# A change to a kernel

A Trainium2 kernel in raw Bass. Each change is traced through the code before it is run; then its result is given, and at the end why.

## The inputs

From the reference program:

~~~python
kernel_name = 'mk_conv_preact_d1_conv_nhwc512_r2_c3d0ce'
_drawn_inputs = setup_inputs
def setup_inputs(seed: int=0):
    np.random.seed(seed)
    _w = jnp.asarray
    def _rec_inputs():
        import jax
        import jax.numpy as jnp
        _gk = jax.random.key(seed)
        x = -0.0003957 + 1 * jax.random.normal(jax.random.fold_in(_gk, 1), (8, 56, 56, 256), jnp.float32)
        return x
    x = _rec_inputs()
    def _L0_conv_setup():
        import jax, jax.numpy as jnp
        import numpy as np
        DIM = 256
        HEADS = 8
        HEAD_DIM = DIM // HEADS
        N_WIN = 7
        TOPK = 4
        SCALE = DIM ** (-0.5)
        def _grid2seq(t, rs):
            B, C, H, W = t.shape
            rh, rw = (H // rs[0], W // rs[1])
            t = t.reshape(B, HEADS, HEAD_DIM, rh, rs[0], rw, rs[1])
            t = t.transpose(0, 1, 3, 5, 4, 6, 2)
            return (t.reshape(B, HEADS, rh * rw, rs[0] * rs[1], HEAD_DIM), rh, rw)
        def _seq2grid(t, rh, rw, rs):
            B, m, nreg, _, d = t.shape
            t = t.reshape(B, m, rh, rw, rs[0], rs[1], d)
            t = t.transpose(0, 1, 6, 2, 4, 3, 5)
            return t.reshape(B, m * d, rh * rs[0], rw * rs[1])
        key = jax.random.key(seed)
        ks = jax.random.split(key, 7)
        B, H, W = (8, 56, 56)
        x = jax.random.normal(ks[0], (B, H, W, DIM), dtype=jnp.float32)
        qkv_w = jax.random.normal(ks[1], (3 * DIM, DIM), dtype=jnp.float32) * DIM ** (-0.5)
        qkv_b = jnp.zeros((3 * DIM,), dtype=jnp.float32)
        lepe_w = jax.random.normal(ks[2], (DIM, 1, 3, 3), dtype=jnp.float32) * 0.1
        lepe_b = jnp.zeros((DIM,), dtype=jnp.float32)
        out_w = jax.random.normal(ks[3], (DIM, DIM), dtype=jnp.float32) * DIM ** (-0.5)
        out_b = jnp.zeros((DIM,), dtype=jnp.float32)
        return {'x': x, 'qkv_w': qkv_w, 'qkv_b': qkv_b, 'lepe_w': lepe_w, 'lepe_b': lepe_b, 'out_w': out_w, 'out_b': out_b}
    _L0_conv_all = _L0_conv_setup()
    _L0_conv_in = {k: v for k, v in _L0_conv_all.items() if k in ('qkv_w', 'qkv_b', 'lepe_w', 'lepe_b', 'out_w', 'out_b')}
    del _L0_conv_all
    return {'x': x, 'L0_conv_qkv_w': _L0_conv_in['qkv_w'], 'L0_conv_qkv_b': _L0_conv_in['qkv_b'], 'L0_conv_lepe_w': _L0_conv_in['lepe_w'], 'L0_conv_lepe_b': _L0_conv_in['lepe_b'], 'L0_conv_out_w': _L0_conv_in['out_w'], 'L0_conv_out_b': _L0_conv_in['out_b']}
def setup_inputs(seed=0):
    import zlib
    import numpy as np
    out = dict(_drawn_inputs(seed))
    spreads = {'L0_conv_qkv_b': (0.0, 0.1), 'L0_conv_lepe_b': (0.0, 0.1), 'L0_conv_out_b': (0.0, 0.1)}
    factors = {}
    for name, (base, spread) in spreads.items():
        noise = np.random.default_rng([zlib.crc32(name.encode()), seed]).standard_normal(out[name].shape)
        drawn = base * np.exp(spread * noise) if base else spread * noise
        out[name] = jnp.asarray(drawn.astype(out[name].dtype))
    for name, factor in factors.items():
        out[name] = (out[name] * factor).astype(out[name].dtype)
    return out
~~~

## The kernel

This version passes the check below.

~~~python
from contextlib import ExitStack
import concourse.bass as bass
from concourse import mybir
F32 = mybir.dt.float32
U32 = mybir.dt.uint32
I32 = mybir.dt.int32
ALU = mybir.AluOpType
ACT = mybir.ActivationFunctionType
AX = mybir.AxisListType
P = 128
NB, H, W, C = 8, 56, 56, 256
HEADS, HD = 8, 32
NWIN, TOPK = 7, 4
RS = H // NWIN
RT = RS * RS
NREG = NWIN * NWIN
ROW = RS * W
TOK = H * W
KC = C // P
HG = P // HD
PAIRS = HEADS // 2
KEYS = TOPK * RT
CH = KEYS // P
TT = 2 * W
NT = ROW // TT
PADW = W + 2
GROUP = C // 32
EPS = 1e-5
SCALE = C ** -0.5
TAPS = 9
IDX_BITS = 6
BY_DMA = (0, 1, 3)
BY_POOL = 2
SLOT = (0, 1, 0, 1, 0, 1, 2)
BACK = (3, 3, 2, 2, 2, 2, 7)
START = 2 * PAIRS + 1
def attention_kernel(nc, x, w_qkv, w_out, b_qkv, b_out, w_tap, b_tap, ident_d, group_d, out):
    x_rows = x.rearrange("g (j p) c -> g p j c", p=TT)
    out_rows = out.rearrange("g (j p) c -> g p j c", p=TT)
    x_img = x.rearrange("(b r) (j p) c -> b p (r j) c", b=NB, p=TT)
    with ExitStack() as ctx:
        def sb(name, shape, dt=F32):
            return ctx.enter_context(nc.sbuf_tensor(name, shape, dt))
        def sem(name):
            return ctx.enter_context(nc.semaphore(name))
        wqkv = sb("wqkv", [P, KC, 3 * C])
        wout = sb("wout", [P, KC, C])
        bqkv = sb("bqkv", [P, 3 * KC])
        bq_scaled = sb("bq_scaled", [P, KC])
        bout = sb("bout", [TT, C])
        taps = sb("taps", [P, KC, TAPS])
        btap = sb("btap", [P, KC])
        ident = sb("ident", [P, P])
        group = sb("group", [P, P])
        x_tok = sb("x_tok", [P, NWIN * NT * C])
        x_in = x_tok[0:TT, :].rearrange("p (t c) -> p t c", c=C)
        v_pad = x_tok[:, 0:KC * PADW * PADW].rearrange("p (k r c) -> p k r c", k=KC, r=PADW)
        xn = sb("xn", [P, KC, TOK])
        k_all = sb("k_all", [P, KC, TOK])
        v_tok = sb("v_tok", [RT, NREG, C])
        lepe = sb("lepe", [P, KC, TOK])
        q_blocks = sb("q_blocks", [P, KC, NWIN, HG, RT])
        o_row = sb("o_row", [P, KC, ROW])
        resid = sb("resid", [TT, NT, C])
        probs = sb("probs", [P, PAIRS, KEYS])
        v_row = probs[:, :, :].rearrange("p a b -> p (a b)")[:, 0:KC * ROW].rearrange("p (k t) -> p k t", k=KC)
        probs_t = sb("probs_t", [P, CH, HEADS * RT])
        k_sel = sb("k_sel", [P, len(set(SLOT)), KC, KEYS])
        v_sel = sb("v_sel", [P, len(set(SLOT)), CH, C])
        neg_max = sb("neg_max", [P, PAIRS])
        denom = sb("denom", [P, PAIRS])
        rdenom = sb("rdenom", [P, PAIRS])
        stats = sb("stats", [P, KC, NWIN, 6])
        mv = sb("mv", [P, KC, 2])
        dev = sb("dev", [P, KC])
        var2 = sb("var2", [P, KC])
        rstd = sb("rstd", [P, KC])
        neg_half = sb("neg_half", [P, KC])
        shift = sb("shift", [P, KC])
        x_sum = sb("x_sum", [P, KC, NREG])
        qk_mean = sb("qk_mean", [P, 2 * KC, NREG])
        affinity = sb("affinity", [NREG, NREG])
        top = sb("top", [NREG, 8])
        top_idx = sb("top_idx", [NREG, 8], U32)
        packed_idx = sb("packed_idx", [NREG, TOPK], I32)
        idx_row = sb("idx_row", [1, NREG], I32)
        bank = [ctx.enter_context(nc.psum_tensor(f"bank{i}", [P, 512], F32)) for i in range(8)]
        weights_in, x_in_done, idx_in = sem("weights_in"), sem("x_in_done"), sem("idx_in")
        v_sel_done = sem("v_sel_done")
        v_sel_in = [sem(f"v_sel_in{i}") for i in range(len(set(SLOT)))]
        resid_in, out_stored = sem("resid_in"), sem("out_stored")
        dve_self = sem("dve_self")
        setup_done, zeros_done = sem("setup_done"), sem("zeros_done")
        x_turned, x_evac, stats_done, mean_done, mean_taken, var_done = map(
            sem, ("x_turned", "x_evac", "stats_done", "mean_done", "mean_taken", "var_done"))
        var_ready, scale_ready, row_normed, region_sums = map(sem, ("var_ready", "scale_ready", "row_normed", "region_sums"))
        var_eps, rstd_ready = sem("var_eps"), sem("rstd_ready")
        v_proj, k_proj, v_evac, k_evac, v_turned, v_tok_evac, pad_clear, pad_evac = map(
            sem, ("v_proj", "k_proj", "v_evac", "k_evac", "v_turned", "v_tok_evac", "pad_clear", "pad_evac"))
        means_proj, means_evac, affinity_done, top_done, lepe_done = map(
            sem, ("means_proj", "means_evac", "affinity_done", "top_done", "lepe_done"))
        q_proj, q_evac_act, q_evac_dve = sem("q_proj"), sem("q_evac_act"), sem("q_evac_dve")
        k_sel_done, scores_done, max_done, exp_done, probs_done = map(
            sem, ("k_sel_done", "scores_done", "max_done", "exp_done", "probs_done"))
        probs_turned, probs_t_evac, attn_done, o_row_done, out_proj, out_evac, resid_ready = map(
            sem, ("probs_turned", "probs_t_evac", "attn_done", "o_row_done", "out_proj", "out_evac", "resid_ready"))
        def by_region(flat):
            return flat.rearrange("p (g r c) -> p r g c", g=NWIN, r=RS)
        def by_image(flat):
            return flat.rearrange("p (r g c) -> p r g c", r=RS, g=NWIN)
        def q_block(s, k, h):
            return q_blocks[s, k, :, h, :].rearrange("p g (r c) -> p r g c", r=RS)
        def slot_uses(g, rc):
            return g * SLOT.count(SLOT[rc]) + SLOT[:rc + 1].count(SLOT[rc])
        def before(r, rc):
            return r - BACK[rc] + 1
        N_WEIGHTS = 8
        def chosen(eng, rr, rc):
            word = eng.value_load(idx_row[0:1, bass.ds(rr * NWIN + rc, 1)])
            return [nc.s_assert_within((word >> (IDX_BITS * j)) & (2 ** IDX_BITS - 1), 0, NREG - 1,
                                       skip_runtime_bounds_check_because="max_index gives one of the 49 regions")
                    for j in range(TOPK)]
        def wait_alone(eng, semaphore, value):
            eng.wait_ge(semaphore, value)
            eng.wait_ge(weights_in, 16 * N_WEIGHTS)
        block = ctx.enter_context(nc.Block())
        @block.sync
        def _(sp):
            sp.dma_start(x_in, x_img[0]).then_inc(x_in_done, 16)
            sp.dma_start(ident[:], ident_d).then_inc(weights_in, 16)
            sp.dma_start(group[:], group_d).then_inc(weights_in, 16)
            sp.dma_start(wqkv[:], w_qkv.rearrange("(k p) o -> p k o", p=P)).then_inc(weights_in, 16)
            sp.dma_start(bqkv[:], b_qkv).then_inc(weights_in, 16)
            sp.dma_start(taps[:], w_tap).then_inc(weights_in, 16)
            sp.dma_start(btap[:], b_tap).then_inc(weights_in, 16)
            sp.dma_start(wout[:], w_out.rearrange("(k p) o -> p k o", p=P)).then_inc(weights_in, 16)
            sp.dma_start(bout[:], b_out).then_inc(weights_in, 16)
            sp.sem_inc(out_stored, START)
            def store_row(g):
                sp.wait_ge(out_evac, START + 2 * g + 2)
                sp.dma_start(out_rows[g], resid[:]).then_inc(out_stored, 16)
            def regions(b, rr, first):
                g = b * NWIN + rr
                for rc in range(NWIN):
                    r = g * NWIN + rc
                    reg = chosen(sp, rr, rc)
                    wait_alone(sp, attn_done, START + before(r, rc))
                    for j in BY_DMA:
                        half = RT * (j % 2)
                        sp.dma_start(v_sel[half:half + RT, SLOT[rc], j // 2, :],
                                     v_tok[:, bass.ds(reg[j], 1), :]).then_inc(v_sel_in[SLOT[rc]], 16)
                    if rc == 2 and not first:
                        store_row(g - 1)
                    if rc == 4:
                        sp.wait_ge(out_stored, START + 16 * g)
                        sp.dma_start(resid[:], x_rows[g]).then_inc(resid_in, 16)
            def image(b, last):
                sp.wait_ge(top_done, b + 1)
                sp.dma_start(idx_row[:], packed_idx[:, 0:1]).then_inc(idx_in, 16)
                wait_alone(sp, idx_in, 16 * (b + 1))
                wait_alone(sp, v_tok_evac, START + 4 * NWIN * (b + 1))
                regions(b, 0, True)
                if not last:
                    sp.wait_ge(lepe_done, NWIN * (b + 1))
                    sp.dma_start(x_in, x_img[b + 1]).then_inc(x_in_done, 16)
                with sp.Fori(1, NWIN) as rr:
                    regions(b, rr, False)
                store_row(b * NWIN + NWIN - 1)
            with sp.Fori(0, NB - 1) as b:
                image(b, False)
            image(NB - 1, True)
            sp.wait_ge(out_stored, START + 16 * NB * NWIN)
        @block.gpsimd
        def _(pool):
            pool.memset(neg_half[:], -0.5).then_inc(zeros_done, 1)
            pool.memset(q_blocks[:, :, :, :, :], 0.0).then_inc(zeros_done, 1)
            def add_bias(g):
                pool.wait_ge(resid_in, 16 * (g + 1))
                pool.tensor_tensor(resid[:], resid[:], bout[:, :].unsqueeze(1).to_broadcast([TT, NT, C]),
                                   ALU.add).then_inc(resid_ready, 1)
            def gather_keys(r, rc, reg):
                pool.wait_ge(scores_done, START + PAIRS * before(r, rc))
                for j in range(TOPK):
                    last = pool.tensor_copy(k_sel[:, SLOT[rc], :, RT * j:RT * (j + 1)],
                                            k_all[:, :, bass.ds(reg[j] * RT, RT)])
                last.then_inc(k_sel_done, 1)
            def gather_values(r, rc, reg):
                pool.wait_ge(attn_done, START + before(r, rc))
                pool.tensor_copy(v_sel[0:RT, SLOT[rc], 1, :],
                                 v_tok[:, bass.ds(reg[BY_POOL], 1), :].rearrange("p n c -> p (n c)")
                                 ).then_inc(v_sel_done, 1)
            def regions(b, rr):
                g = b * NWIN + rr
                reg = None
                for rc in range(NWIN):
                    reg, reg_before = chosen(pool, rr, rc), reg
                    gather_keys(g * NWIN + rc, rc, reg)
                    if rc:
                        gather_values(g * NWIN + rc - 1, rc - 1, reg_before)
                gather_values(g * NWIN + NWIN - 1, NWIN - 1, reg)
                add_bias(g)
            pool.sem_inc(pad_evac, START)
            pool.wait_ge(weights_in, 16 * N_WEIGHTS)
            with pool.Fori(0, NB) as b:
                pool.wait_ge(zeros_done, 2)
                pool.wait_ge(var_eps, b + 1)
                pool.tensor_tensor(rstd[:], var2[:], neg_half[:], ALU.pow).then_inc(rstd_ready, 1)
                wait_alone(pool, x_turned, KC * NWIN * (b + 1))
                pool.memset(v_pad[:, :, 0:PADW:PADW - 1, :], 0.0).then_inc(pad_clear, 1)
                pool.memset(v_pad[:, :, 1:PADW - 1, 0:PADW:PADW - 1], 0.0).then_inc(pad_clear, 1)
                with pool.Fori(0, NWIN) as rr:
                    pool.wait_ge(v_evac, START + KC * (b * NWIN + rr + 1))
                    for k in range(KC):
                        last = pool.tensor_copy(
                            v_pad[:, k, bass.ds(rr * RS + 1, RS), 1:1 + W].rearrange("p r (g c) -> p r g c", g=NWIN),
                            by_region(v_row[:, k, :]))
                    last.then_inc(pad_evac, 1)
                pool.wait_ge(idx_in, 16 * (b + 1))
                wait_alone(pool, k_evac, START + KC * NWIN * (b + 1))
                with pool.Fori(0, NWIN) as rr:
                    regions(b, rr)
        @block.scalar
        def _(act):
            act.wait_ge(weights_in, 16 * N_WEIGHTS)
            act.wait_ge(setup_done, 1)
            for s in (x_evac, v_evac, k_evac, v_tok_evac, probs_t_evac):
                act.sem_inc(s, START)
            def q_evac(g, k):
                act.wait_ge(q_proj, KC * g + k + 1)
                for h in range(HG // 2):
                    s = slice(HD * h, HD * (h + 1))
                    last = act.activation(q_block(s, k, h), by_image(bank[7][s, 0:ROW]), ACT.Identity,
                                          bias=bq_scaled[s, k:k + 1], scale=SCALE)
                last.then_inc(q_evac_act, 1)
            def probs_t_out(r, k):
                act.wait_ge(probs_turned, KC * r + k + 1)
                if k == 0:
                    act.wait_ge(attn_done, START + r)
                act.copy(probs_t[:, k, :], bank[4 + k][:, :]).then_inc(probs_t_evac, 1)
            def exp(r, p):
                act.wait_ge(max_done, PAIRS * r + p + 1)
                act.activation(probs[:, p, :], bank[p][:, 0:KEYS], ACT.Exp, bias=neg_max[:, p:p + 1],
                               accum_out=denom[:, p:p + 1]).then_inc(exp_done, 1)
            def regions(b, rr, last):
                g = b * NWIN + rr
                for rc in range(NWIN):
                    r = g * NWIN + rc
                    more = not (last and rc == NWIN - 1)
                    if more:
                        exp(r + 1, 0)
                    if rc == NWIN - 1 and not last:
                        q_evac(g + 1, 1)
                    if more:
                        exp(r + 1, 1)
                    probs_t_out(r, 0)
                    if rc == NWIN - 2 and not last:
                        q_evac(g + 1, 0)
                    probs_t_out(r, 1)
                    if more:
                        exp(r + 1, 2)
                        exp(r + 1, 3)
            with act.Fori(0, NB) as b:
                for t in range(NWIN):
                    for k in range(KC):
                        n = KC * t + k
                        act.wait_ge(x_turned, KC * NWIN * b + n + 1)
                        act.copy(xn[:, k, ROW * t:ROW * (t + 1)], bank[n % 4][:, 0:ROW]).then_inc(x_evac, 1)
                act.wait_ge(scale_ready, b + 1)
                with act.Fori(0, NWIN) as rr:
                    g = b * NWIN + rr
                    for k in range(KC):
                        act.activation(xn[:, k, bass.ds(rr * ROW, ROW)], xn[:, k, bass.ds(rr * ROW, ROW)], ACT.Identity,
                                       bias=shift[:, k:k + 1], scale=rstd[:, k:k + 1]).then_inc(row_normed, 1)
                    act.wait_ge(v_turned, START + 4 * g)
                    act.wait_ge(pad_evac, START + g)
                    for k in range(KC):
                        act.wait_ge(v_proj, KC * g + k + 1)
                        act.activation(by_region(v_row[:, k, :]), by_image(bank[2 + k][:, 0:ROW]), ACT.Identity,
                                       bias=bqkv[:, 2 * KC + k:2 * KC + k + 1]).then_inc(v_evac, 1)
                    for k in range(KC):
                        act.wait_ge(k_proj, KC * g + k + 1)
                        act.activation(by_region(k_all[:, k, bass.ds(rr * ROW, ROW)]), by_image(bank[k][:, 0:ROW]),
                                       ACT.Identity, bias=bqkv[:, KC + k:KC + k + 1]).then_inc(k_evac, 1)
                    for m in range(4):
                        act.wait_ge(v_turned, START + 4 * g + m + 1)
                        n = min(2, NWIN - 2 * m)
                        act.copy(v_tok[:, bass.ds(rr * NWIN + 2 * m, n), :],
                                 bank[4 + m][0:RT, 0:n * C].rearrange("p (n c) -> p n c", n=n)).then_inc(v_tok_evac, 1)
                act.wait_ge(means_proj, b + 1)
                for m in range(2 * KC):
                    act.activation(qk_mean[:, m, :], bank[0][:, NREG * m:NREG * (m + 1)], ACT.Identity,
                                   bias=bqkv[:, m:m + 1], scale=1.0 / RT).then_inc(means_evac, 1)
                for k in range(KC):
                    q_evac(b * NWIN, k)
                for p in range(PAIRS):
                    exp(b * NREG, p)
                with act.Fori(0, NWIN - 1) as rr:
                    regions(b, rr, False)
                regions(b, NWIN - 1, True)
        @block.vector
        def _(dve):
            own = [0]
            def settle(ins, base):
                own[0] += 1
                ins.then_inc(dve_self, 1)
                wait_alone(dve, dve_self, base + own[0])
            dve.wait_ge(weights_in, 16 * N_WEIGHTS)
            dve.tensor_scalar(bq_scaled[:], bqkv[:, 0:KC], SCALE, None, ALU.mult).then_inc(setup_done, 1)
            PER_REGION = PAIRS
            SELF_A2 = 2
            SELF_TOP = 5
            LEPE_ROW = KC * (TAPS - 1)
            IN_B = SELF_A2 + SELF_TOP + NWIN * LEPE_ROW
            PER_IMAGE = SELF_A2 + SELF_TOP + NWIN * LEPE_ROW + NREG * PER_REGION
            def lepe_row(base, rr):
                o = [lepe[:, k, bass.ds(rr * ROW, ROW)].rearrange("p (r c) -> p r c", c=W) for k in range(KC)]
                for t in range(TAPS):
                    for k in range(KC):
                        src = v_pad[:, k, bass.ds(rr * RS + t // 3, RS), t % 3:t % 3 + W]
                        if t == 0:
                            ins = dve.tensor_scalar(o[k], src, taps[:, k, 0:1], btap[:, k:k + 1], ALU.mult, ALU.add)
                        else:
                            dve.wait_ge(dve_self, base + KC * (t - 1) + k + 1)
                            ins = dve.scalar_tensor_tensor(o[k], src, taps[:, k, t:t + 1], o[k], ALU.mult, ALU.add)
                        if t < TAPS - 1:
                            ins.then_inc(dve_self, 1)
                        elif k == KC - 1:
                            ins.then_inc(lepe_done, 1)
            def sums_row(b, rr):
                dve.wait_ge(row_normed, KC * (b * NWIN + rr + 1))
                for k in range(KC):
                    ins = dve.tensor_reduce(
                        x_sum[:, k, bass.ds(rr * NWIN, NWIN)],
                        xn[:, k, bass.ds(rr * ROW, ROW)].rearrange("p (r g c) -> p g r c", r=RS, g=NWIN), AX.XY, ALU.add)
                ins.then_inc(region_sums, 1)
            for s in (out_evac, o_row_done):
                dve.sem_inc(s, START)
            def q_evac(g, k):
                dve.wait_ge(q_proj, KC * g + k + 1)
                for h in range(HG // 2, HG):
                    s = slice(HD * h, HD * (h + 1))
                    last = dve.tensor_scalar(q_block(s, k, h), by_image(bank[7][s, 0:ROW]), SCALE,
                                             bq_scaled[s, k:k + 1], ALU.mult, ALU.add)
                last.then_inc(q_evac_dve, 1)
            def out_half(g, m):
                if m == 0:
                    dve.wait_ge(resid_ready, g + 1)
                dve.wait_ge(out_proj, 2 * g + m + 1)
                dve.tensor_tensor(resid[:, 2 * m:2 * m + 2, :],
                                  bank[7][0:TT, :].rearrange("p (j c) -> p j c", j=2),
                                  resid[:, 2 * m:2 * m + 2, :], ALU.add).then_inc(out_evac, 1)
            def maximum(r, p):
                dve.wait_ge(scores_done, START + PAIRS * r + p + 1)
                dve.tensor_reduce(neg_max[:, p:p + 1], bank[p][:, 0:KEYS], AX.X, ALU.max,
                                  negate=True).then_inc(max_done, 1)
            def invert(r, p):
                dve.wait_ge(exp_done, PAIRS * r + p + 1)
                dve.reciprocal(rdenom[:, p:p + 1], denom[:, p:p + 1]).then_inc(dve_self, 1)
            def divide(p, base):
                dve.wait_ge(dve_self, base + p + 1)
                dve.tensor_scalar(probs[:, p, :], probs[:, p, :], rdenom[:, p:p + 1], None,
                                  ALU.mult).then_inc(probs_done, 1)
            def take_region(r, rr, rc):
                dve.wait_ge(attn_done, START + r + 1)
                cols = slice(RS * rc, RS * (rc + 1))
                dve.tensor_tensor(o_row[:, :, :].rearrange("p k (r c) -> p k r c", c=W)[:, :, :, cols],
                                  bank[6][:, 0:KC * RT].rearrange("p (k r c) -> p k r c", k=KC, r=RS),
                                  lepe[:, :, bass.ds(rr * ROW, ROW)].rearrange("p k (r c) -> p k r c", c=W)[:, :, :, cols],
                                  ALU.add).then_inc(o_row_done, 1)
            def normalized(r, p, base):
                invert(r, p)
                divide(p, base)
            def regions(b, rr, first, last):
                g = b * NWIN + rr
                for rc in range(NWIN):
                    r = g * NWIN + rc
                    base = b * PER_IMAGE + IN_B + (rr * NWIN + rc) * PER_REGION
                    more = not (last and rc == NWIN - 1)
                    if more:
                        maximum(r + 1, 0)
                    normalized(r, 2, base)
                    if rc == 1 and not first:
                        out_half(g - 1, 1)
                    if rc == NWIN - 1 and not last:
                        q_evac(g + 1, 1)
                    if more:
                        maximum(r + 1, 1)
                    normalized(r, 3, base)
                    if more:
                        normalized(r + 1, 0, base + PER_REGION)
                    if rc:
                        take_region(r - 1, rr, rc - 1)
                    elif not first:
                        take_region(r - 1, rr - 1, NWIN - 1)
                    if rc == NWIN - 2 and not last:
                        q_evac(g + 1, 0)
                    if more:
                        maximum(r + 1, 2)
                    if rc == 0 and not first:
                        out_half(g - 1, 0)
                    if more:
                        normalized(r + 1, 1, base + PER_REGION)
                        maximum(r + 1, 3)
            with dve.Fori(0, NB) as b:
                for t in range(NWIN):
                    for k in range(KC):
                        dve.wait_ge(x_evac, START + KC * NWIN * b + KC * t + k + 1)
                        last = dve.bn_stats(stats[:, k, t, :], xn[:, k, ROW * t:ROW * (t + 1)])
                last.then_inc(stats_done, 1)
                wait_alone(dve, stats_done, b + 1)
                own[0] = 0
                base = b * PER_IMAGE
                for k in range(KC):
                    last = dve.bn_aggr(mv[:, k, :], stats[:, k, :, :])
                last.then_inc(mean_done, 1)
                dve.wait_ge(mean_taken, b + 1)
                settle(dve.tensor_tensor(dev[:], mv[:, :, 0], bank[4][:, 0:KC], ALU.subtract), base)
                settle(dve.tensor_tensor(dev[:], dev[:], dev[:], ALU.mult), base)
                dve.tensor_tensor(var2[:], dev[:], mv[:, :, 1], ALU.add).then_inc(var_done, 1)
                dve.wait_ge(var_ready, b + 1)
                dve.tensor_scalar(var2[:], bank[5][:, 0:KC], EPS, None, ALU.add).then_inc(var_eps, 1)
                dve.wait_ge(rstd_ready, b + 1)
                dve.scalar_tensor_tensor(shift[:], bank[4][:, 0:KC], -1.0, rstd[:], ALU.mult,
                                         ALU.mult).then_inc(scale_ready, 1)
                sums_row(b, 0)
                wait_alone(dve, pad_clear, 2 * (b + 1))
                with dve.Fori(1, NWIN) as rr:
                    sums_row(b, rr)
                    dve.wait_ge(pad_evac, START + b * NWIN + rr + 1)
                    lepe_row(b * PER_IMAGE + SELF_A2 + (rr - 1) * LEPE_ROW, rr - 1)
                own[0] = SELF_A2 + (NWIN - 1) * LEPE_ROW
                dve.wait_ge(affinity_done, b + 1)
                settle(dve.tensor_copy(affinity[:], bank[6][0:NREG, 0:NREG]), base)
                settle(dve.max(top[:], affinity[:]), base)
                settle(dve.max_index(top_idx[:], top[:], affinity[:]), base)
                word = top_idx[:, TOPK - 1:TOPK]
                for j in range(TOPK - 2, -1, -1):
                    ins = dve.scalar_tensor_tensor(packed_idx[:, j:j + 1], word, float(2 ** IDX_BITS),
                                                   top_idx[:, j:j + 1], ALU.mult, ALU.add)
                    word = packed_idx[:, j:j + 1]
                    if j:
                        settle(ins, base)
                    else:
                        ins.then_inc(top_done, 1)
                lepe_row(base + SELF_A2 + SELF_TOP + (NWIN - 1) * LEPE_ROW, NWIN - 1)
                for k in range(KC):
                    q_evac(b * NWIN, k)
                for p in range(PAIRS):
                    maximum(b * NREG, p)
                for p in range(2):
                    normalized(b * NREG, p, base + IN_B)
                regions(b, 0, True, False)
                with dve.Fori(1, NWIN - 1) as rr:
                    regions(b, rr, False, False)
                regions(b, NWIN - 1, False, True)
                take_region(b * NREG + NREG - 1, NWIN - 1, NWIN - 1)
                for m in range(2):
                    out_half(b * NWIN + NWIN - 1, m)
        @block.tensor
        def _(pe):
            pe.wait_ge(weights_in, 16 * N_WEIGHTS)
            pe.wait_ge(zeros_done, 2)
            def project(dst, col, rr, done):
                for k in range(KC):
                    last = pe.matmul(dst[:, 0:ROW], wqkv[:, k, col:col + P], xn[:, k, bass.ds(rr * ROW, ROW)],
                                     start=(k == 0), stop=(k == KC - 1))
                last.then_inc(done, 1)
            for s in (scores_done, attn_done, v_turned):
                pe.sem_inc(s, START)
            def project_q(g, rr, k):
                if k:
                    pe.wait_ge(q_evac_act, KC * g + 1)
                    pe.wait_ge(q_evac_dve, KC * g + 1)
                else:
                    pe.wait_ge(out_evac, START + 2 * (g - 1))
                project(bank[7], P * k, rr, q_proj)
            def out_half(g, m):
                if m == 0:
                    pe.wait_ge(o_row_done, START + NWIN * (g + 1))
                pe.wait_ge(out_evac, START + 2 * g + m)
                for j in (2 * m, 2 * m + 1):
                    for k in range(KC):
                        last = pe.matmul(bank[7][0:TT, C * (j % 2):C * (j % 2 + 1)],
                                         o_row[:, k, TT * j:TT * (j + 1)], wout[:, k, :],
                                         start=(k == 0), stop=(k == KC - 1))
                last.then_inc(out_proj, 1)
            def scores(r, g, rc, p):
                k, h = divmod(2 * p, HG)
                if p == 0:
                    pe.wait_ge(k_sel_done, r + 1)
                if rc == 0 and h == 0:
                    pe.wait_ge(q_evac_act, KC * g + k + 1)
                    pe.wait_ge(q_evac_dve, KC * g + k + 1)
                pe.matmul(bank[p][:, 0:KEYS], q_blocks[:, k, rc, h:h + 2, :].rearrange("p h t -> p (h t)"),
                          k_sel[:, SLOT[rc], k, :], start=True, stop=True).then_inc(scores_done, 1)
            def turn_probs(r, p):
                k = p // 2
                if p % 2 == 0:
                    pe.wait_ge(probs_t_evac, START + KC * (r - 1) + k + 1)
                pe.wait_ge(probs_done, PAIRS * r + p + 1)
                for c in range(CH):
                    at = P * (CH * (p % 2) + c)
                    t = pe.transpose(bank[4 + k][:, at:at + P], probs[:, p, P * c:P * (c + 1)], ident[:])
                if p % 2:
                    t.then_inc(probs_turned, 1)
            def attend(g, r, rc):
                pe.wait_ge(v_sel_in[SLOT[rc]], 16 * len(BY_DMA) * slot_uses(g, rc))
                pe.wait_ge(v_sel_done, r + 1)
                pe.wait_ge(o_row_done, START + r)
                for k in range(KC):
                    pe.wait_ge(probs_t_evac, START + KC * r + k + 1)
                    for c in range(CH):
                        for h in range(HG):
                            head = HG * k + h
                            at = RT * (2 * CH * (h // 2) + 2 * c + h % 2)
                            last = pe.matmul(bank[6][HD * h:HD * (h + 1), RT * k:RT * (k + 1)],
                                             v_sel[:, SLOT[rc], c, HD * head:HD * (head + 1)],
                                             probs_t[:, k, at:at + RT],
                                             start=(c == 0), stop=(c == CH - 1))
                last.then_inc(attn_done, 1)
            def regions(b, rr, first, last):
                g = b * NWIN + rr
                for rc in range(NWIN):
                    r = g * NWIN + rc
                    for p in range(PAIRS):
                        turn_probs(r, p)
                        if rc + 1 < NWIN:
                            scores(r + 1, g, rc + 1, p)
                        elif not last:
                            scores(r + 1, g + 1, 0, p)
                        if p == 0 and rc == 1 and not first:
                            out_half(g - 1, 1)
                        if p == 0 and rc == NWIN - 1 and not last:
                            project_q(g + 1, rr + 1, 1)
                        if p == 1 and rc:
                            attend(g, r - 1, rc - 1)
                        elif p == 1 and not first:
                            attend(g - 1, r - 1, NWIN - 1)
                        if p == 1 and rc == NWIN - 2 and not last:
                            project_q(g + 1, rr + 1, 0)
                        if p == 2 and rc == 0 and not first:
                            out_half(g - 1, 0)
            with pe.Fori(0, NB) as b:
                pe.wait_ge(x_in_done, 16 * (b + 1))
                pe.wait_ge(out_evac, START + 2 * NWIN * b)
                for t in range(NWIN):
                    for k in range(KC):
                        n = KC * t + k
                        if n >= 4:
                            pe.wait_ge(x_evac, START + KC * NWIN * b + n - 3)
                        for j in range(NT):
                            last = pe.transpose(bank[n % 4][:, TT * j:TT * (j + 1)],
                                                x_in[:, NT * t + j, P * k:P * (k + 1)], ident[0:TT, 0:TT])
                        last.then_inc(x_turned, 1)
                pe.wait_ge(mean_done, b + 1)
                pe.matmul(bank[4][:, 0:KC], group[:], mv[:, :, 0], start=True, stop=True).then_inc(mean_taken, 1)
                pe.wait_ge(var_done, b + 1)
                pe.matmul(bank[5][:, 0:KC], group[:], var2[:], start=True, stop=True).then_inc(var_ready, 1)
                pe.wait_ge(scale_ready, b + 1)
                wait_alone(pe, x_evac, START + KC * NWIN * (b + 1))
                with pe.Fori(0, NWIN) as rr:
                    g = b * NWIN + rr
                    pe.wait_ge(row_normed, KC * (g + 1))
                    pe.wait_ge(v_evac, START + KC * g)
                    for k in range(KC):
                        project(bank[2 + k], 2 * C + P * k, rr, v_proj)
                    pe.wait_ge(k_evac, START + KC * g)
                    for k in range(KC):
                        project(bank[k], C + P * k, rr, k_proj)
                    pe.wait_ge(v_evac, START + KC * (g + 1))
                    wait_alone(pe, v_tok_evac, START + 4 * g)
                    for reg in range(NWIN):
                        for k in range(KC):
                            at = C * (reg % 2) + P * k
                            last = pe.transpose(bank[4 + reg // 2][0:RT, at:at + P],
                                                v_row[:, k, RT * reg:RT * (reg + 1)], ident[:])
                        if reg % 2 or reg == NWIN - 1:
                            last.then_inc(v_turned, 1)
                pe.wait_ge(region_sums, NWIN * (b + 1))
                pe.wait_ge(k_evac, START + KC * NWIN * (b + 1))
                for m in range(2 * KC):
                    for k in range(KC):
                        last = pe.matmul(bank[0][:, NREG * m:NREG * (m + 1)], wqkv[:, k, P * m:P * (m + 1)],
                                         x_sum[:, k, :], start=(k == 0), stop=(k == KC - 1))
                last.then_inc(means_proj, 1)
                pe.wait_ge(means_evac, 2 * KC * (b + 1))
                pe.wait_ge(v_tok_evac, START + 4 * NWIN * (b + 1))
                for k in range(KC):
                    last = pe.matmul(bank[6][0:NREG, 0:NREG], qk_mean[:, k, :], qk_mean[:, KC + k, :],
                                     start=(k == 0), stop=(k == KC - 1))
                last.then_inc(affinity_done, 1)
                for k in range(KC):
                    project_q(b * NWIN, 0, k)
                for p in range(PAIRS):
                    scores(b * NREG, b * NWIN, 0, p)
                regions(b, 0, True, False)
                with pe.Fori(1, NWIN - 1) as rr:
                    regions(b, rr, False, False)
                regions(b, NWIN - 1, False, True)
                attend(b * NWIN + NWIN - 1, b * NREG + NREG - 1, NWIN - 1)
                for m in range(2):
                    out_half(b * NWIN + NWIN - 1, m)
def kernel(x, L0_conv_qkv_w, L0_conv_qkv_b, L0_conv_lepe_w, L0_conv_lepe_b, L0_conv_out_w, L0_conv_out_b):
    import numpy as np
    import concourse.bacc as bacc
    from concourse.bass_utils import run_bass_kernel_spmd as run
    def chunked(a):
        a = np.asarray(a)
        return np.ascontiguousarray(np.moveaxis(a.reshape(-1, P, *a.shape[1:]), 0, 1))
    arrays = {
        "x": np.ascontiguousarray(np.asarray(x).reshape(NB * NWIN, ROW, C)),
        "w_qkv": np.ascontiguousarray(np.asarray(L0_conv_qkv_w).T),
        "w_out": np.ascontiguousarray(np.asarray(L0_conv_out_w).T),
        "b_qkv": chunked(L0_conv_qkv_b),
        "b_out": np.ascontiguousarray(np.broadcast_to(np.asarray(L0_conv_out_b), (TT, C))),
        "w_tap": chunked(np.asarray(L0_conv_lepe_w).reshape(C, TAPS)),
        "b_tap": chunked(L0_conv_lepe_b),
        "ident": np.eye(P, dtype=np.float32),
        "group": np.kron(np.eye(P // GROUP), np.full((GROUP, GROUP), 1.0 / GROUP)).astype(np.float32),
    }
    nc = bacc.Bacc("TRN2", target_bir_lowering=False, num_devices=1)
    args = [nc.dram_tensor(f"{n}_dram", list(a.shape), F32, kind="ExternalInput").ap() for n, a in arrays.items()]
    out = nc.dram_tensor("out_dram", [NB * NWIN, ROW, C], F32, kind="ExternalOutput").ap()
    attention_kernel(nc, *args, out)
    r = run(nc, [{f"{n}_dram": a for n, a in arrays.items()}], core_ids=[0])
    return r.results[0]["out_dram"].reshape(NB, H, W, C)
~~~

## The check

Each version is built for the chip and then run in the instruction-level simulator with its race detector on. The run must end, and the outputs must be finite and agree with the reference within bounds. A version can fail by a data race, a semaphore race, a deadlock, NaN or inf, wrong values, a read of memory that it has not written, or a refusal by the build. The simulator fills memory that was never written with NaN and refuses most reads of bytes that still belong to an earlier tile.

## Change 1, to the kernel above

~~~diff
--- before.py
+++ after.py
@@ -28,6 +28,7 @@
 EPS = 1e-5
 SCALE = C ** -0.5
 TAPS = 9
+ACT_TAPS = 3
 IDX_BITS = 6
 BY_DMA = (0, 1, 3)
 BY_POOL = 2
@@ -67,6 +68,9 @@
         probs_t = sb("probs_t", [P, CH, HEADS * RT])
         k_sel = sb("k_sel", [P, len(set(SLOT)), KC, KEYS])
         v_sel = sb("v_sel", [P, len(set(SLOT)), CH, C])
+        tap_products = [probs_t[:, :, 0:ROW],
+                        k_sel[:, :, :, :].rearrange("p s k t -> p (s k t)")[:, 0:KC * ROW].rearrange(
+                            "p (k t) -> p k t", k=KC)]
         neg_max = sb("neg_max", [P, PAIRS])
         denom = sb("denom", [P, PAIRS])
         rdenom = sb("rdenom", [P, PAIRS])
@@ -99,6 +103,7 @@
             sem, ("v_proj", "k_proj", "v_evac", "k_evac", "v_turned", "v_tok_evac", "pad_clear", "pad_evac"))
         means_proj, means_evac, affinity_done, top_done, lepe_done = map(
             sem, ("means_proj", "means_evac", "affinity_done", "top_done", "lepe_done"))
+        taps_done, taps_added, lepe_begun = sem("taps_done"), sem("taps_added"), sem("lepe_begun")
         q_proj, q_evac_act, q_evac_dve = sem("q_proj"), sem("q_evac_act"), sem("q_evac_dve")
         k_sel_done, scores_done, max_done, exp_done, probs_done = map(
             sem, ("k_sel_done", "scores_done", "max_done", "exp_done", "probs_done"))
@@ -110,6 +115,10 @@
             return flat.rearrange("p (r g c) -> p r g c", r=RS, g=NWIN)
         def q_block(s, k, h):
             return q_blocks[s, k, :, h, :].rearrange("p g (r c) -> p r g c", r=RS)
+        def lepe_row(k, rr):
+            return lepe[:, k, bass.ds(rr * ROW, ROW)].rearrange("p (r c) -> p r c", c=W)
+        def tap_input(t, k, rr):
+            return v_pad[:, k, bass.ds(rr * RS + t // 3, RS), t % 3:t % 3 + W]
         def slot_uses(g, rc):
             return g * SLOT.count(SLOT[rc]) + SLOT[:rc + 1].count(SLOT[rc])
         def before(r, rc):
@@ -199,7 +208,22 @@
                         gather_values(g * NWIN + rc - 1, rc - 1, reg_before)
                 gather_values(g * NWIN + NWIN - 1, NWIN - 1, reg)
                 add_bias(g)
+            def pad_row(b, rr):
+                pool.wait_ge(v_evac, START + KC * (b * NWIN + rr + 1))
+                for k in range(KC):
+                    last = pool.tensor_copy(
+                        v_pad[:, k, bass.ds(rr * RS + 1, RS), 1:1 + W].rearrange("p r (g c) -> p r g c", g=NWIN),
+                        by_region(v_row[:, k, :]))
+                last.then_inc(pad_evac, 1)
+            def add_taps(g, rr):
+                row = lepe[:, :, bass.ds(rr * ROW, ROW)]
+                pool.wait_ge(taps_done, ACT_TAPS * g + 2)
+                pool.tensor_tensor(row, row, tap_products[0], ALU.add).then_inc(taps_added, 1)
+                pool.wait_ge(taps_done, ACT_TAPS * g + 3)
+                pool.wait_ge(taps_added, g + 1)
+                pool.tensor_tensor(row, row, tap_products[1], ALU.add).then_inc(lepe_begun, 1)
             pool.sem_inc(pad_evac, START)
+            pool.sem_inc(lepe_begun, START)
             pool.wait_ge(weights_in, 16 * N_WEIGHTS)
             with pool.Fori(0, NB) as b:
                 pool.wait_ge(zeros_done, 2)
@@ -208,13 +232,11 @@
                 wait_alone(pool, x_turned, KC * NWIN * (b + 1))
                 pool.memset(v_pad[:, :, 0:PADW:PADW - 1, :], 0.0).then_inc(pad_clear, 1)
                 pool.memset(v_pad[:, :, 1:PADW - 1, 0:PADW:PADW - 1], 0.0).then_inc(pad_clear, 1)
-                with pool.Fori(0, NWIN) as rr:
-                    pool.wait_ge(v_evac, START + KC * (b * NWIN + rr + 1))
-                    for k in range(KC):
-                        last = pool.tensor_copy(
-                            v_pad[:, k, bass.ds(rr * RS + 1, RS), 1:1 + W].rearrange("p r (g c) -> p r g c", g=NWIN),
-                            by_region(v_row[:, k, :]))
-                    last.then_inc(pad_evac, 1)
+                pad_row(b, 0)
+                with pool.Fori(1, NWIN) as rr:
+                    pad_row(b, rr)
+                    add_taps(b * NWIN + rr - 1, rr - 1)
+                add_taps(b * NWIN + NWIN - 1, NWIN - 1)
                 pool.wait_ge(idx_in, 16 * (b + 1))
                 wait_alone(pool, k_evac, START + KC * NWIN * (b + 1))
                 with pool.Fori(0, NWIN) as rr:
@@ -225,6 +247,44 @@
             act.wait_ge(setup_done, 1)
             for s in (x_evac, v_evac, k_evac, v_tok_evac, probs_t_evac):
                 act.sem_inc(s, START)
+            def normalize(rr):
+                for k in range(KC):
+                    act.activation(xn[:, k, bass.ds(rr * ROW, ROW)], xn[:, k, bass.ds(rr * ROW, ROW)], ACT.Identity,
+                                   bias=shift[:, k:k + 1], scale=rstd[:, k:k + 1]).then_inc(row_normed, 1)
+            def multiply_taps(g, rr, whole=False):
+                act.wait_ge(pad_evac, START + g + (1 if whole else 2))
+                act.wait_ge(lepe_begun, START + g)
+                for t in range(ACT_TAPS):
+                    for k in range(KC):
+                        if t == 0:
+                            last = act.activation(lepe_row(k, rr), tap_input(t, k, rr), ACT.Identity,
+                                                  bias=btap[:, k:k + 1], scale=taps[:, k, t:t + 1])
+                        else:
+                            last = act.activation(
+                                tap_products[t - 1][:, k, :].rearrange("p (r c) -> p r c", c=W),
+                                tap_input(t, k, rr), ACT.Copy, scale=taps[:, k, t:t + 1])
+                    last.then_inc(taps_done, 1)
+            def qkv_row(b, rr, first, last):
+                g = b * NWIN + rr
+                act.wait_ge(v_turned, START + 4 * g)
+                act.wait_ge(pad_evac, START + g)
+                for k in range(KC):
+                    act.wait_ge(v_proj, KC * g + k + 1)
+                    act.activation(by_region(v_row[:, k, :]), by_image(bank[2 + k][:, 0:ROW]), ACT.Identity,
+                                   bias=bqkv[:, 2 * KC + k:2 * KC + k + 1]).then_inc(v_evac, 1)
+                for k in range(KC):
+                    act.wait_ge(k_proj, KC * g + k + 1)
+                    act.activation(by_region(k_all[:, k, bass.ds(rr * ROW, ROW)]), by_image(bank[k][:, 0:ROW]),
+                                   ACT.Identity, bias=bqkv[:, KC + k:KC + k + 1]).then_inc(k_evac, 1)
+                if not last:
+                    normalize(rr + 1)
+                for m in range(4):
+                    act.wait_ge(v_turned, START + 4 * g + m + 1)
+                    n = min(2, NWIN - 2 * m)
+                    act.copy(v_tok[:, bass.ds(rr * NWIN + 2 * m, n), :],
+                             bank[4 + m][0:RT, 0:n * C].rearrange("p (n c) -> p n c", n=n)).then_inc(v_tok_evac, 1)
+                if not first:
+                    multiply_taps(g - 1, rr - 1)
             def q_evac(g, k):
                 act.wait_ge(q_proj, KC * g + k + 1)
                 for h in range(HG // 2):
@@ -266,30 +326,16 @@
                         act.wait_ge(x_turned, KC * NWIN * b + n + 1)
                         act.copy(xn[:, k, ROW * t:ROW * (t + 1)], bank[n % 4][:, 0:ROW]).then_inc(x_evac, 1)
                 act.wait_ge(scale_ready, b + 1)
-                with act.Fori(0, NWIN) as rr:
-                    g = b * NWIN + rr
-                    for k in range(KC):
-                        act.activation(xn[:, k, bass.ds(rr * ROW, ROW)], xn[:, k, bass.ds(rr * ROW, ROW)], ACT.Identity,
-                                       bias=shift[:, k:k + 1], scale=rstd[:, k:k + 1]).then_inc(row_normed, 1)
-                    act.wait_ge(v_turned, START + 4 * g)
-                    act.wait_ge(pad_evac, START + g)
-                    for k in range(KC):
-                        act.wait_ge(v_proj, KC * g + k + 1)
-                        act.activation(by_region(v_row[:, k, :]), by_image(bank[2 + k][:, 0:ROW]), ACT.Identity,
-                                       bias=bqkv[:, 2 * KC + k:2 * KC + k + 1]).then_inc(v_evac, 1)
-                    for k in range(KC):
-                        act.wait_ge(k_proj, KC * g + k + 1)
-                        act.activation(by_region(k_all[:, k, bass.ds(rr * ROW, ROW)]), by_image(bank[k][:, 0:ROW]),
-                                       ACT.Identity, bias=bqkv[:, KC + k:KC + k + 1]).then_inc(k_evac, 1)
-                    for m in range(4):
-                        act.wait_ge(v_turned, START + 4 * g + m + 1)
-                        n = min(2, NWIN - 2 * m)
-                        act.copy(v_tok[:, bass.ds(rr * NWIN + 2 * m, n), :],
-                                 bank[4 + m][0:RT, 0:n * C].rearrange("p (n c) -> p n c", n=n)).then_inc(v_tok_evac, 1)
+                normalize(0)
+                qkv_row(b, 0, True, False)
+                with act.Fori(1, NWIN - 1) as rr:
+                    qkv_row(b, rr, False, False)
+                qkv_row(b, NWIN - 1, False, True)
                 act.wait_ge(means_proj, b + 1)
                 for m in range(2 * KC):
                     act.activation(qk_mean[:, m, :], bank[0][:, NREG * m:NREG * (m + 1)], ACT.Identity,
                                    bias=bqkv[:, m:m + 1], scale=1.0 / RT).then_inc(means_evac, 1)
+                multiply_taps(b * NWIN + NWIN - 1, NWIN - 1, True)
                 for k in range(KC):
                     q_evac(b * NWIN, k)
                 for p in range(PAIRS):
@@ -309,19 +355,17 @@
             PER_REGION = PAIRS
             SELF_A2 = 2
             SELF_TOP = 5
-            LEPE_ROW = KC * (TAPS - 1)
+            LEPE_ROW = KC * (TAPS - ACT_TAPS - 1)
             IN_B = SELF_A2 + SELF_TOP + NWIN * LEPE_ROW
             PER_IMAGE = SELF_A2 + SELF_TOP + NWIN * LEPE_ROW + NREG * PER_REGION
-            def lepe_row(base, rr):
-                o = [lepe[:, k, bass.ds(rr * ROW, ROW)].rearrange("p (r c) -> p r c", c=W) for k in range(KC)]
-                for t in range(TAPS):
-                    for k in range(KC):
-                        src = v_pad[:, k, bass.ds(rr * RS + t // 3, RS), t % 3:t % 3 + W]
-                        if t == 0:
-                            ins = dve.tensor_scalar(o[k], src, taps[:, k, 0:1], btap[:, k:k + 1], ALU.mult, ALU.add)
-                        else:
-                            dve.wait_ge(dve_self, base + KC * (t - 1) + k + 1)
-                            ins = dve.scalar_tensor_tensor(o[k], src, taps[:, k, t:t + 1], o[k], ALU.mult, ALU.add)
+            def add_lepe_taps(base, g, rr):
+                dve.wait_ge(lepe_begun, START + g + 1)
+                for t in range(ACT_TAPS, TAPS):
+                    for k in range(KC):
+                        if t > ACT_TAPS:
+                            dve.wait_ge(dve_self, base + KC * (t - ACT_TAPS - 1) + k + 1)
+                        ins = dve.scalar_tensor_tensor(lepe_row(k, rr), tap_input(t, k, rr), taps[:, k, t:t + 1],
+                                                       lepe_row(k, rr), ALU.mult, ALU.add)
                         if t < TAPS - 1:
                             ins.then_inc(dve_self, 1)
                         elif k == KC - 1:
@@ -423,11 +467,9 @@
                 dve.scalar_tensor_tensor(shift[:], bank[4][:, 0:KC], -1.0, rstd[:], ALU.mult,
                                          ALU.mult).then_inc(scale_ready, 1)
                 sums_row(b, 0)
-                wait_alone(dve, pad_clear, 2 * (b + 1))
                 with dve.Fori(1, NWIN) as rr:
                     sums_row(b, rr)
-                    dve.wait_ge(pad_evac, START + b * NWIN + rr + 1)
-                    lepe_row(b * PER_IMAGE + SELF_A2 + (rr - 1) * LEPE_ROW, rr - 1)
+                    add_lepe_taps(b * PER_IMAGE + SELF_A2 + (rr - 1) * LEPE_ROW, b * NWIN + rr - 1, rr - 1)
                 own[0] = SELF_A2 + (NWIN - 1) * LEPE_ROW
                 dve.wait_ge(affinity_done, b + 1)
                 settle(dve.tensor_copy(affinity[:], bank[6][0:NREG, 0:NREG]), base)
@@ -442,7 +484,7 @@
                         settle(ins, base)
                     else:
                         ins.then_inc(top_done, 1)
-                lepe_row(base + SELF_A2 + SELF_TOP + (NWIN - 1) * LEPE_ROW, NWIN - 1)
+                add_lepe_taps(base + SELF_A2 + SELF_TOP + (NWIN - 1) * LEPE_ROW, b * NWIN + NWIN - 1, NWIN - 1)
                 for k in range(KC):
                     q_evac(b * NWIN, k)
                 for p in range(PAIRS):
~~~

### Trace

1. The diff, hunk by hunk.
- `ACT_TAPS = 3` is new.
- `tap_products`: two views of shape [128, 2, 448], over `probs_t[:, :, 0:ROW]` and over the first 896 of the 1536 elements of `k_sel`.
- New semaphores `taps_done`, `taps_added`, `lepe_begun`.
- Helpers `lepe_row` and `tap_input` index `lepe` and `v_pad`.
- Pool: `pad_row`, `add_taps`, and `lepe_begun` preset to START = 9.
- Pool loop: pad row rr, then add taps for row rr−1, then a tail call.
- ACT: `normalize`, `multiply_taps`, `qkv_row`.
- ACT loop peeled; row rr+1 is normalized inside row rr; last `multiply_taps` after the means.
- DVE: `LEPE_ROW` = 10; `add_lepe_taps` covers taps 3 to 8.
- DVE: the `pad_clear` and `pad_evac` waits are removed.
- DVE tail call renamed.

2. Shapes and operands. `probs_t` is [128, 2, 512], so columns 0:448 fit with CH = KC = 2. No allocation is added. The Pool adds touch only SBUF. The Trainium skill, "ScalarE: Activation LUTs", states that scale may be a [128,1] pointer operand, which covers `scale=taps[:, k, t:t + 1]`. Whether the builder accepts a pointer scale with `ACT.Copy` is not shown; that call carries no bias.

3. Counts. `taps_done` rises 3 per row: t=0 gives 3g+1, t=1 gives 3g+2 (`tap_products[0]`), t=2 gives 3g+3. The Pool waits match these. Each `add_taps` raises `taps_added` once and `lepe_begun` once, so the waits g+1 and START+g+1 are exact. DVE increments `dve_self` for t = 3..7, twice each: 10 = `LEPE_ROW`. At t=4, k=0 the wait is base+1, the increment of t=3, k=0. At t=8, k=1 it is base+10. `lepe_done` still rises once per row.

4. Can the new chain deadlock? Image 0:
- ACT `qkv_row(0,1)` waits `pad_evac` ≥ 10, given by `pad_row(0,0)`, then writes V row 1 (`v_evac` = 13).
- Pool `pad_row(0,1)` waits 9+4 = 13, then `pad_evac` = 11.
- `multiply_taps(0,0)` waits `pad_evac` ≥ 11 and `lepe_begun` ≥ 9; both are met.
- Pool adds row 0 (`lepe_begun` = 10) and only then reaches `pad_row(0,2)`, whose `v_evac` ≥ 15 needs only `pad_evac` ≥ 11.
- Last row, g=6: ACT waits `means_proj`, which needs `region_sums` = 7. DVE's `sums_row(0,6)` comes after `add_lepe_taps` of row 4, fed from `qkv_row(0,5)`. Row 5 is fed from `qkv_row(0,6)`, before the means wait.
- `multiply_taps(6,6,True)` waits `pad_evac` ≥ 16 and `lepe_begun` ≥ 15, both given before Pool's tail call.
- Pool's tail call precedes `idx_in`, and DVE raises `top_done` before its tail call.

Every wait has a reachable producer.

5. Do the new waits skip increments? ACT already waited 9+g on `pad_evac`; the new 9+g+2 with g = 0 is 11, one step after the 10 of the same `qkv_row`. The value 12 needs V row 2, which ACT issues later. `taps_done` 3g+4 follows ACT's wait on `lepe_begun` ≥ 9+g+1. All increments come from one engine each. No semaphore race shows.

6. Reuse of the scratch within an image. ACT overwrites both views for row g+1 only after `lepe_begun` ≥ 9+g+1, the completion of Pool's second add. The first add is ordered before it by `pool.wait_ge(taps_added, g + 1)`, which also closes the Pool-to-Pool read of `row`. Both views are written by ACT before Pool's first read, so no NaN enters.

7. The scratch against attention.
- `gather_keys` writes `k_sel` after Pool's last add, which reads it. Pool waits `idx_in`, which follows `top_done`; DVE waited only `lepe_begun` ≥ 15 (row 5) before that. The tail add for row 6 and the first `gather_keys` copy are therefore consecutive Pool instructions with no semaphore between them: a write after read on the same partitions, where each Q7 core serves its own 16. The skill's warning in "GPSIMD Engine Reference" concerns reads of partitions another core wrote, which is not this case.
- ACT's writes to `k_sel` precede the gather through `taps_done` ≥ 21.
- `probs_t_out(r,0)` follows `exp`, which waits `max_done`; DVE issues `maximum` after waiting `lepe_begun` ≥ 16. The `probs_t` reads are complete.
- Next image: ACT waited `x_turned`, raised by PE transposes after all `scores` and `attend` matmuls, and PE waited `out_evac` ≥ START+14b, which also covers the last `take_region` read of `lepe`.

8. `normalize(rr + 1)` moved. PE waits `row_normed` ≥ 2(g+1) and DVE the same; the increments keep row order, 14 per image. It touches a row nobody is reading yet. Bank use is unchanged.

9. The removed wait. `wait_alone(dve, pad_clear, 2 * (b + 1))` is gone, and no engine now waits on `pad_clear`, though both memsets still increment it. Who orders the border zeros before their readers?
- Writer 1: `pool.memset(v_pad[:, :, 0:PADW:PADW - 1, :], 0.0)`, rows 0 and 57. Writer 2: columns 0 and 57 of rows 1 to 56.
- First reader: ACT `tap_input(0, 0, 0)` = rows 0..7, columns 0..55. That includes row 0 and column 0.
- ACT's waits before it: `pad_evac` ≥ 11 and `lepe_begun` ≥ 9. The second is the preset and carries nothing.
- `pad_evac` ≥ 11 is raised by the last copy of `pad_row(0,1)`, issued after the memsets on Pool. Pool never waits on `pad_clear` in between.

10. Does that later increment prove the memsets landed? The same page states that an instruction completes when all eight cores have drained their reads and writes, and that the queue is strict FIFO per core. It does not state that completion of a later instruction covers the writes of an earlier one. The passing code relies on that reading for `for k ...: last = pool.tensor_copy(...)` with one increment on `last`, where the k=0 copy has no increment of its own. The memsets differ in one respect: they carry their own increment on `pad_clear`, which no reader observes. On the machine, each core finishes its memset share before its copy share, and the copy completes only after all cores finish, so the data is in place. For the detector the edge is formal: memset, Pool order, copy, `pad_evac`, ACT. It has the same form as the edge that orders the k=0 copy, and as the first `neg_half`/`q_blocks` pair counted on one semaphore. The chain exists by in-order completion on Pool; the line that closes it is `last.then_inc(pad_evac, 1)`. DVE's reads inherit it through `taps_done` and `lepe_begun`.

11. Values. Row = (tap0·v + bias) + tap1·v + tap2·v + taps 3..8, the same nine terms in fp32. Row rr reads padded rows up to 8rr+9, written by `pad_row(rr+1)`, which is the +2 wait; row 6 needs only the border row 57. The next `x_in` load waits `lepe_done` ≥ 7(b+1), which follows ACT's `v_pad` reads through the same chain.

12. Weighing. No deadlock, count error or unwritten read is found. Three residual risks remain: the border read with `pad_clear` unwaited, closed by `last.then_inc(pad_evac, 1)` and ACT's wait on it; the same-engine write after read on `k_sel` in step 7, resting on per-core order; and the pointer scale with `ACT.Copy`, whose builder check is not shown. The riskiest is the border read. None is certain on any schedule, so a pass is expected, with a data race the likeliest alternative.

Verdict before the run: it passes the check (chance of passing: 62 in 100).

### Result

The version failed with a data race.

~~~text
RaceCondition: Single-core race (core 0)
WRITE(k_sel) without proper synchronization with prior op READ(k_sel) which is Pool instruction #38, but this WRITE is only synchronized with Pool instructions through #37.
Prior Instruction I-1405 :  PL TensorTensor wait:S[taps_added]>=R[Pool_tmp_1402] out=[dt.float32@lepe_set+2688:[[6272, 128], [3136, 2], [1, 448]]] in=[dt.float32@lepe_set+2688:[[6272, 128], [3136, 2], [1, 448]], dt.float32@k_sel_set:[[1536, 128], [1, 896]]] op=AluOpType.add  update:S[lepe_begun]++1
Current Instruction I-1437 :  PL TensorCopy out=[dt.float32@k_sel_set:[[1536, 128], [256, 2], [1, 64]]] in=[dt.float32@k_all_set:R[Pool_tmp_1444][[6272, 128], [3136, 2], [1, 64]]] 
~~~

## Trying a fix

Step 7 found it: read #38 is the tail `tap_products[1]` add for row 6; I-1437 is the first `gather_keys` copy. Pool's `taps_added` wait covers only through #37. Pool must observe #38's own `lepe_begun` increment, START + 7(b+1), before gathering; one wait per image suffices.

~~~diff
--- before.py
+++ after.py
@@ -238,4 +238,5 @@
                     add_taps(b * NWIN + rr - 1, rr - 1)
                 add_taps(b * NWIN + NWIN - 1, NWIN - 1)
+                pool.wait_ge(lepe_begun, START + NWIN * (b + 1))
                 pool.wait_ge(idx_in, 16 * (b + 1))
                 wait_alone(pool, k_evac, START + KC * NWIN * (b + 1))
~~~

The wait reaches 16 in image 0 only with the tail add's increment, so its `k_sel` read is complete before any gather. Pool issued that add earlier, so no cycle arises, and the next increment follows the wait in Pool order. Earlier rows overwrite the scratch only through ACT's existing wait. Remaining risk: the border reads without `pad_clear`, or a fault in later images that the stop hid; in-order Pool completion makes the first unlikely. Chance of passing: 88 in 100.

The patched version passed the check.

The pass confirms that the wait for the tail add's own increment closes the reported race and that no further fault shows in the eight images; nothing was run on a chip. It cures the fault. It gives up only the freedom of a Pool core to start gathering while another core is still finishing that add; the taps stay split over ACT, Pool and DVE. No other place needs mending.

## Why change 1 failed

The deciding rule comes from the message: Pool program order does not order a write after a read; a wait or an explicit drain must. Before the change only PE read `k_sel`, and the `scores_done` wait guarded `gather_keys`. The message is stricter than the Trainium skill's "GPSIMD Engine Reference", which warns of reads of another core's writes; here each core touches only its own partitions, so harm on a chip looks unlikely (not run).

The trace in hindsight. Step 7 named the exact pair, "a write after read on the same partitions", then dismissed it because the skill's warning "is not this case". It took the absence of a warning as reason enough to rely on Pool order for a write after a read, and step 12 kept the pair only as a residual risk. The printed code showed `lepe_begun` reaching 16 on that add with only DVE waiting for that value in the same image, and no Pool wait before the first gather copy that follows from DVE's.

Step 12's "None is certain on any schedule" is false: the edge is missing on every schedule. Step 12 also ranked the border read first, yet the patched version still has no wait on `pad_clear` and keeps the `ACT.Copy` pointer scale.

Step 10 has two errors. The `neg_half`/`q_blocks` pair is no parallel, since each memset increments `zeros_done` and readers wait for 2. The per-core FIFO statement is true, but its source is the TensorE page, not the page that the step names.

To carry over. When a change aliases scratch onto a buffer that Pool later overwrites, find the last Pool read of the scratch and check that the first overwrite follows, directly or through another engine, a wait on that read's own increment or on that of a later Pool compute instruction, or an explicit drain of Pool after that read. Check the peeled tail call in particular, since the detector did not accept Pool program order for this write after read.
